# A change to a kernel

A Trainium2 kernel in raw Bass. Each change is traced through the code before it is run; then its result is given, and at the end why.

## The inputs

From the reference program:

~~~python
kernel_name = 'mk_hybrid_d2_jaxref_r8_736aa7'
~~~

The reference program's inputs, by name, type and shape:

~~~text
L0_attn_a_x: float32 [8, 256, 128]
L0_attn_a_W_q: float32 [64, 128]
L0_attn_a_W_k: float32 [64, 128]
L0_attn_a_W_v: float32 [1024, 128]
L0_attn_a_W_nudge: float32 [16, 4, 4]
L0_attn_a_chamber_bonus: float32 [16, 16]
L0_attn_a_W_out: float32 [128, 1024]
L0_attn_a_simple_roots: float32 [4, 4]
L0_attn_b_Wq: float32 [128, 1024]
L0_attn_b_Wk: float32 [128, 512]
L0_attn_b_Wv: float32 [128, 512]
L0_attn_b_Wo: float32 [1024, 128]
L0_ffn_W1: float32 [8, 128, 512]
L0_ffn_b1: float32 [8, 512]
L0_ffn_W2: float32 [8, 512, 128]
L0_ffn_b2: float32 [8, 128]
L0_ffn_Wr: float32 [128, 8]
L0_ffn_br: float32 [8]
L1_attn_a_b: float32 [256, 256]
L1_attn_a_Wqkv: float32 [128, 384]
L1_attn_a_bqkv: float32 [384]
L1_attn_a_Wout: float32 [128, 128]
L1_attn_a_bout: float32 [128]
L1_attn_b_ln_w: float32 [128]
L1_attn_b_ln_b: float32 [128]
L1_attn_b_Wq: float32 [128, 128]
L1_attn_b_Wk: float32 [128, 128]
L1_attn_b_Wv: float32 [128, 256]
L1_attn_b_conv_q: float32 [128, 4]
L1_attn_b_conv_k: float32 [128, 4]
L1_attn_b_conv_v: float32 [256, 4]
L1_attn_b_Wb: float32 [128, 4]
L1_attn_b_Wa: float32 [128, 4]
L1_attn_b_A_log: float32 [4]
L1_attn_b_dt_bias: float32 [4]
L1_attn_b_Wg: float32 [128, 256]
L1_attn_b_norm_w: float32 [64]
L1_attn_b_Wo: float32 [256, 128]
L1_ffn_w_gate: float32 [352, 128]
L1_ffn_w_up: float32 [352, 128]
L1_ffn_w_down: float32 [128, 352]
~~~

## The kernel

This version passes the check below. Parts that the changes do not touch are left out, as marked.

~~~python
from contextlib import ExitStack
import numpy as np
import concourse.bass as bass
from concourse import mybir
from concourse.alu_op_type import AluOpType as ALU
F32 = mybir.dt.float32
BF16 = mybir.dt.bfloat16
I32 = mybir.dt.int32
U32 = mybir.dt.uint32
ACT = mybir.ActivationFunctionType
AX = mybir.AxisListType.X
P = 128
D = 128
B, T = 8, 256
NT = B * T // P
TB = T // P
# ... lines 17 to 44 left out
def rsqrt_refined(link, nc, r, root, x, tmp, last=None):
# ... lines 46 to 59 left out
        block = ctx.enter_context(nc.Block())
        @block.sync
        def _(sp):
            sp.dma_start(g.x[:], dram["x"].rearrange("(n p) d -> p n d", p=P)).then_inc(g.x_loaded, 16)
            for name, tile, src in g.loads:
                if name not in g.groups:
                    continue
                sp.dma_start(tile, src).then_inc(g.loaded[name], 16)
# ... lines 68 to 85 left out
        def _(dve):
            dve.wait_ge(made, 9)
            nc.vector.tensor_copy(g.iota[:], g.iota_i[:, 0:32]).then_inc(made, 1)
def norm_block(nc, g, name, src, dst, dstT, gain=None, shift=None):
    GROUP = 4
    with ExitStack() as ctx:
# ... lines 92 to 99 left out
        block = ctx.enter_context(nc.Block())
        @block.vector
        def _(dve):
            dve.wait_ge(g.x_loaded, 16)
            for n in range(NT):
                nc.vector.bn_stats(stats[:, n, :], src[:, n, :]).then_inc(chain, 1)
            dve.wait_ge(chain, NT)
            for n in range(NT):
                nc.vector.bn_aggr(moments[:, n, :], stats[:, n, :]).then_inc(chain, 1)
            dve.wait_ge(chain, 2 * NT)
            nc.vector.tensor_scalar(var_eps[:], moments[:, :, 1], EPS, None, ALU.add).then_inc(var_ready, 1)
            dve.wait_ge(rstd_ready, 1)
            for n in range(NT):
                nc.vector.tensor_scalar(dst[:, n, :], src[:, n, :], moments[:, n, 0:1], rstd[:, n:n + 1],
                                        ALU.subtract, ALU.mult).then_inc(normed, 1)
        @block.gpsimd
        def _(pool):
            pool.wait_ge(var_ready, 1)
            nc.gpsimd.tensor_tensor(rstd[:], var_eps[:], g.neg_half[:, 0:NT], ALU.pow).then_inc(rstd_ready, 1)
        if dstT is not None:
            @block.tensor
            def _(pe):
                for n in range(NT):
                    pe.wait_ge(normed, n + 1)
                    nc.tensor.transpose(tp[:, n // GROUP, n % GROUP * P:n % GROUP * P + P], dst[:, n, :],
                                        g.ident[:]).then_inc(turned, 1)
            @block.scalar
            def _(act):
                if gain is not None:
                    act.wait_ge(g.loaded["L1b"], 16 * g.n_loads["L1b"])
                for c in range(NT // GROUP):
                    act.wait_ge(turned, GROUP * (c + 1))
                    nc.scalar.activation(dstT[:, c * GROUP * P:(c + 1) * GROUP * P], tp[:, c, :], ACT.Identity,
                                         scale=1.0 if gain is None else gain,
                                         bias=0.0 if shift is None else shift).then_inc(stored, 1)
                act.wait_ge(stored, NT // GROUP)
E_, F_ = 8, 512
NS = NT + E_ - 1
FC = F_ // P
def route_block(nc, g, r):
    with ExitStack() as ctx:
# ... lines 141 to 145 left out
        mx = s.sb("mx", [P, NT])
# ... lines 147 to 161 left out
        shift = s.sb("shift", [P, E_])
# ... lines 163 to 169 left out
        block = ctx.enter_context(nc.Block())
        @block.tensor
        def _(pe):
            pe.wait_ge(g.loaded["moe"], 16 * g.n_loads["moe"])
            for n in range(NT):
                ins = nc.tensor.matmul(lg[:, n, :], lhsT=g.xnT[:, n * P:(n + 1) * P], rhs=g.Wr[:],
                                       start=True, stop=True)
            ins.then_inc(logits_ready, 1)
            pe.wait_ge(onehot_ready, 1)
            nc.tensor.matmul(pre[:], lhsT=g.strict[:], rhs=oh[:], start=True, stop=True)
            nc.tensor.matmul(tot[:], lhsT=g.ones[:], rhs=oh[:], start=True, stop=True).then_inc(counts_ready, 1)
        @block.scalar
        def _(act):
            act.wait_ge(centred, 1)
            nc.scalar.activation(ex[:], first[:], ACT.Exp).then_inc(exps_ready, 1)
        @block.vector
        def _(dve):
# ... lines 187 to 192 left out
            link(nc.vector.tensor_reduce(mx[:], L[:], AX, ALU.max))
            mxb = mx[:].unsqueeze(2).to_broadcast([P, NT, E_])
# ... lines 195 to 214 left out
            link(nc.vector.scalar_tensor_tensor(shift[:], tstart[:], float(P), cumx[:, :, 0], ALU.mult, ALU.subtract))
            link(nc.vector.tensor_tensor(base[:], cumx[:], shift[:].unsqueeze(2).to_broadcast([P, E_, NT]), ALU.add))
# ... lines 217 to 225 left out
def experts_block(nc, g, r):
    with ExitStack() as ctx:
# ... lines 228 to 243 left out
        block = ctx.enter_context(nc.Block())
# ... lines 245 to 247 left out
        def _(pool):
            if r.tag == "0":
                nc.gpsimd.memset(xs[:], 0.0).then_inc(zeroed, 1)
                pool.wait_ge(zeroed, 1)
                pool.dma_start(g.sorted_x.rearrange("(n p) d -> p n d", p=P), xs[:]).then_inc(scattered, 16)
                pool.wait_ge(scattered, 16)
            z = 16 if r.tag == "0" else 0
            for n in range(NT):
                pool.indirect_dma_start(out=g.sorted_x, out_offset=bass.IndirectOffsetOnAxis(ap=r.slot[:, n:n + 1], axis=0),
                                        in_=g.xn[:, n, :], in_offset=None).then_inc(scattered, 16)
            pool.wait_ge(y_out, 16 * NS)
            for n in range(NT):
                pool.indirect_dma_start(out=yg[:, n, :], out_offset=None, in_=g.sorted_y,
                                        in_offset=bass.IndirectOffsetOnAxis(ap=r.slot[:, n:n + 1], axis=0)
                                        ).then_inc(gathered, 16)
        @block.sync
        def _(sp):
            z = 16 if r.tag == "0" else 0
            sp.wait_ge(scattered, 16 * NT + z)
            for k, (a, c) in enumerate(parts):
                sp.dma_start(xs[:, a:c, :], g.sorted_x.rearrange("(n p) d -> p n d", p=P)[:, a:c, :]).then_inc(sorted_in, 16)
            for j in range(NS):
                sp.wait_ge(y_biased, j + 1)
                sp.dma_start(g.sorted_y[j * P:(j + 1) * P, :], ys[:, j, :]).then_inc(y_out, 16)
# ... lines 272 to 307 left out
        def _(act):
            for j in range(NS):
                act.wait_ge(hb_ready, j + 1)
                if j >= 2:
                    act.wait_ge(h_turned, j - 1)
                nc.scalar.activation(h[:, j % 2, :], hb[:, j % 2, :], ACT.Gelu).then_inc(gelu_ready, 1)
                act.wait_ge(h_turned, j + 1)
                if j >= 2:
                    act.wait_ge(y_ready, j - 1)
                nc.scalar.activation(hT[:, j % 2, :, :].rearrange("p c k -> p (c k)"), ps_t[:, j % 2, :], ACT.Copy).then_inc(hT_ready, 1)
# ... lines 318 to 357 left out
H_, DH, DV = 16, 4, 64
GR = 4
HG = H_ // GR
def chamber_prepare_block(nc, g, a):
    HD = H_ * DH
    with ExitStack() as ctx:
# ... lines 364 to 382 left out
        block = ctx.enter_context(nc.Block())
# ... lines 384 to 411 left out
        def _(act):
            act.wait_ge(qk_ready, 1)
            nc.scalar.activation(square[:].rearrange("p n c -> p (n c)"), pq[:].rearrange("p a b -> p (a b)"), ACT.Square).then_inc(squared, 1)
            act.wait_ge(n2_ready, 1)
            nc.scalar.activation(root[:], norm2[:], ACT.Sqrt).then_inc(rn_ready, 1)
            for c in range(4):
                act.wait_ge(turned, 4 * (c + 1))
                nc.scalar.activation(qkT[:, 4 * c:4 * c + 4, :].rearrange("p n c -> p (n c)"), pt[:, c, :], ACT.Copy).then_inc(qkT_ready, 1)
            act.wait_ge(nudged, 1)
            nc.scalar.activation(square[:, :, 0:HD], pqv[:, :, 0:HD], ACT.Square).then_inc(squared, 1)
            nc.scalar.activation(sig[:].rearrange("p (n h) r -> p n (h r)", n=NT), pqv[:, :, HD:2 * HD], ACT.Sigmoid, scale=3.0).then_inc(sigmoid_ready, 1)
            act.wait_ge(n2_ready, 2)
            nc.scalar.activation(root[:, 0:NT * H_], norm2[:, 0:NT * H_], ACT.Sqrt).then_inc(rn_ready, 1)
        @block.vector
        def _(dve):
# ... lines 427 to 466 left out
            by_tile = lambda m: m[:, :, 0].rearrange("p (b j h) -> p b j h", b=B, j=TB)
# ... lines 468 to 472 left out
            nc.vector.tensor_scalar(a.negmax[:].rearrange("p (b j) h -> p j b h", j=TB),
                                    pt[:, 1, 0:T].rearrange("p (j b h) -> p j b h", j=TB, b=B), -1.0, None, ALU.mult).then_inc(done, 1)
# ... lines 475 to 477 left out
def chamber_attention_block(nc, g, a):
# ... lines 479 to 481 left out
    with ExitStack() as ctx:
        s = Scope(nc, ctx, "cha")
        SR = 3
# ... lines 485 to 488 left out
        pr = s.sb("pr", [P, SR, T + P])
        rden = s.sb("rden", [P, 2, TB, 2])
        o = s.sb("o", [P, 2, TB, H_ * DV])
        oT = s.sb("oT", [P, 8, T])
        ps_s = s.ps("ps_s", [P, SR, 512])
        o_banks = s.ps("ps_o", [P, 2, 512])
        ps_o = [o_banks[:, k, 0:TB * 2 * (DV + 1)].rearrange("p (j h v) -> p j h v", j=TB, h=2) for k in range(2)]
# ... lines 496 to 498 left out
        (zeroed, widened, w_turned, w_stored, v_ready, v_stored, scored, expd, masked, summed, o_ready,
         o_turned, o_stored, proj, added, chain, kept, split_ready) = map(s.sem, (
             "zeroed", "widened", "w_turned", "w_stored", "v_ready", "v_stored", "scored", "expd", "masked", "summed",
             "o_ready", "o_turned", "o_stored", "proj", "added", "chain", "kept", "split_ready"))
        block = ctx.enter_context(nc.Block())
# ... lines 504 to 508 left out
        def _(pool):
# ... lines 510 to 515 left out
            def widen(b):
                if b >= 2:
                    pool.wait_ge(w_turned, NW * (b - 1))
                bonus = a.bonus3[:].rearrange("p k (j b h) -> p j h k b", j=TB, b=B)
                negmax = a.negmax3[:].rearrange("p k (b j h) -> p j h k b", j=TB, b=B)
# ... lines 521 to 524 left out
            for b in range(B):
                for h in range(H_):
                    i = b * H_ + h
                    pool.wait_ge(expd, i + 1)
                    diag = pr[:, i % SR, :].rearrange("p (a c) -> p a c", c=P)[:, 0:3:2, :]
                    nc.gpsimd.affine_select(out=diag, in_=diag, compare_op=ALU.is_ge, fill=0.0, base=0,
                                            pattern=[[0, 2], [1, P]], channel_multiplier=-1).then_inc(masked, 1)
                if b + 2 < B:
                    widen(b + 2)
        @block.tensor
        def _(pe):
            def prepare(b):
# ... lines 537 to 572 left out
            def values(b, h):
# ... lines 574 to 581 left out
                p = pr[:, i % SR, :]
                out = ps_o[k % 2][:, :, h % 2, :]
                nc.tensor.matmul(out[:, 0], lhsT=p[:, 0:P], rhs=V[:, b % 2, 0, h, :], start=True, stop=True)
                nc.tensor.matmul(out[:, 1], lhsT=p[:, P:T], rhs=V[:, b % 2, 0, h, :], start=True, stop=False)
                nc.tensor.matmul(out[:, 1], lhsT=p[:, T:T + P], rhs=V[:, b % 2, 1, h, :], start=False, stop=True).then_inc(summed, 1)
            def project(b):
                pe.wait_ge(o_ready, PAIRS * (b + 1))
                for j in range(TB):
                    for c in range(2):
                        i = NO * b + 2 * j + c
                        if i % 2 == 0:
                            pe.wait_ge(w_stored, NW * min(b + 2, B))
# ... lines 594 to 599 left out
                for j in range(TB):
                    pe.wait_ge(o_stored, NO * b + 2 * j + 2)
                    pe.wait_ge(v_stored, NV * min(b + 2, B))
                    if b or j:
                        pe.wait_ge(added, TB * b + j)
                    for c in range(8):
                        ins = nc.tensor.matmul(ps_v[:, 0:D], lhsT=oT[:, c, j * P:(j + 1) * P], rhs=g.Wao[:, c, :],
                                               start=(c == 0), stop=(c == 7))
                    ins.then_inc(proj, 1)
            prepare(0)
            for b in range(B):
# ... lines 611 to 615 left out
                if b + 1 < B:
                    prepare(b + 1)
                project(b)
        @block.scalar
        def _(act):
            def prepare(b):
                for i in range(NW * b, NW * b + NW):
                    act.wait_ge(w_turned, i + 1)
                    qk, j = divmod(i % NW, TB)
                    if b >= 2 and i % NW == 0:
                        act.wait_ge(scored, H_ * (b - 1))
                    nc.scalar.activation(wideT[:, b % 2, qk, :, j * P:(j + 1) * P], ps_t[:, i % 2, :].rearrange("p (t c) -> p t c", t=HG),
                                         ACT.Copy).then_inc(w_stored, 1)
                for i in range(NV * b, NV * b + NV):
                    j, c = divmod(i % NV, 2)
                    act.wait_ge(v_ready, i + 1)
                    if b >= 2 and i % NV == 0:
                        act.wait_ge(summed, H_ * (b - 1))
                    nc.scalar.activation(V[:, b % 2, j, 8 * c:8 * c + 8, 0:DV], ps_v[:].rearrange("p (h v) -> p h v", v=DV),
                                         ACT.Copy).then_inc(v_stored, 1)
            prepare(0)
            for b in range(B):
                for h in range(H_):
                    i = b * H_ + h
                    act.wait_ge(scored, i + 1)
                    if i >= SR:
                        act.wait_ge(summed, i - SR + 1)
                    nc.scalar.activation(pr[:, i % SR, :], ps_s[:, i % SR, 0:T + P], ACT.Exp).then_inc(expd, 1)
                if b + 1 < B:
                    prepare(b + 1)
                for i in range(NO * b, NO * b + NO):
                    j, c = divmod(i % NO, 2)
                    act.wait_ge(o_turned, i + 1)
                    if b and i % NO == 0:
                        act.wait_ge(proj, TB * b)
                    nc.scalar.activation(oT[:, 4 * c:4 * c + 4, j * P:(j + 1) * P],
                                         ps_t[:, i % 2, :].rearrange("p (q c) -> p q c", q=4), ACT.Copy).then_inc(o_stored, 1)
        @block.vector
        def _(dve):
# ... lines 655 to 675 left out
                            link.issue(nc.vector.tensor_tensor(source(rest[:], qk), source(src, qk), rows(qk, groups)[:, :, :, 0, :], ALU.subtract))
                        link.settle()
                        src = rest[:]
            dve.wait_ge(zeroed, 3)
            split_qk(0)
            split_qk(1)
            for b in range(B):
                if b and b + 1 < B:
                    split_qk(b + 1)
                for pair in range(PAIRS):
                    k = b * PAIRS + pair
                    dve.wait_ge(summed, 2 * (k + 1))
                    if b >= 2 and pair == 0:
                        dve.wait_ge(o_turned, NO * (b - 1))
                    link(nc.vector.reciprocal(rden[:, k % 2], ps_o[k % 2][:, :, :, DV]))
                    nc.vector.tensor_tensor(o[:, b % 2, :, pair * 2 * DV:(pair + 1) * 2 * DV].rearrange("p j (h v) -> p j h v", v=DV),
                                            ps_o[k % 2][:, :, :, 0:DV], rden[:, k % 2].unsqueeze(3).to_broadcast([P, TB, 2, DV]),
                                            ALU.mult).then_inc(o_ready, 1)
                for j in range(TB):
                    dve.wait_ge(proj, TB * b + j + 1)
                    n = b * TB + j
                    nc.vector.tensor_tensor(g.x[:, n, :], ps_v[:, 0:D], g.x[:, n, :], ALU.add).then_inc(added, 1)
def chamber_attention(nc, g):
    with ExitStack() as ctx:
        s = Scope(nc, ctx, "ch")
        norm_block(nc, g, "chln", g.x, g.xn, g.xnT)
        a = type("Chamber", (), {})()
        a.qk = g.xn
        a.bonus = s.sb("bonus", [P, TB, B, H_])
        a.negmax = s.sb("negmax", [P, NT, H_])
        a.bonus3 = s.sb("bonus3", [P, 3, NT * H_], BF16)
        a.negmax3 = s.sb("negmax3", [P, 3, NT * H_], BF16)
        chamber_prepare_block(nc, g, a)
        chamber_attention_block(nc, g, a)
def attention_block(nc, g, tag, heads, kv_heads, causal, w):
    with ExitStack() as ctx:
        s = Scope(nc, ctx, "at" + tag)
        NQK = heads + kv_heads
        BK = (NQK + 1) // 2
        VW = kv_heads * D
        C0 = P if causal else T
# ... lines 717 to 723 stand in the diff
        pr = s.sb("pr", [P, 2, 2 * T])
        prT = s.sb("prT", [P, 2, 2 * T])
        oT = s.sb("oT", [P, 2, heads, T])
        mx = s.sb("mx", [P, 2, TB])
        negm = s.sb("negm", [P, 2, TB])
        total = s.sb("total", [P, 2, TB])
        inv = s.sb("inv", [P, 2, TB])
        ps_q = s.ps("ps_q", [P, 512])
        ps_v = s.ps("ps_v", [P, 512])
        ps_s = s.ps("ps_s", [P, 2, 512])
        ps_p = s.ps("ps_p", [P, 2, 512])
        ps_o = s.ps("ps_o", [P, 2, 512])
        (qk_made, rotated, qk_ready, v_made, v_ready, scored, maxed, expd, inverted, scaled, p_turned,
         pT_ready, summed, oT_ready, proj, added, chain) = map(s.sem, (
             "qk_made", "rotated", "qk_ready", "v_made", "v_ready", "scored", "maxed", "expd", "inverted", "scaled",
# ... lines 739 to 751 stand in the diff
                    for u in range(2 * c, min(2 * c + 2, NQK)):
# ... lines 753 to 759 stand in the diff
                    if b >= NBUF and j == 0:
                        pe.wait_ge(added, TB * (b - NBUF + 1))
                    nc.tensor.matmul(ps_v[:, 0:VW], lhsT=g.xnT[:, n * P:(n + 1) * P], rhs=w.v, start=True, stop=True).then_inc(v_made, 1)
            def scores(i):
                b, h = divmod(i, heads)
                if h == 0:
                    pe.wait_ge(qk_ready, BK * (b + 1))
                if i >= 2:
                    pe.wait_ge(expd, i - 1)
                k = heads + h * kv_heads // heads
                for j in range(TB):
                    out = ps_s[:, i % 2, span(j)]
                    ins = nc.tensor.matmul(out, lhsT=qkT[:, b % NBUF, h, j * P:(j + 1) * P],
                                           rhs=qkT[:, b % NBUF, k, 0:out.shape[1]], start=True, stop=not causal)
                    if causal:
                        ins = nc.tensor.matmul(ps_s[:, i % 2, span(j).stop - P:span(j).stop], lhsT=g.ident_b[:], rhs=g.mask_b[:],
                                               start=False, stop=True)
                ins.then_inc(scored, 1)
            def turn(i):
                pe.wait_ge(scaled, i + 1)
                if i >= 2:
                    pe.wait_ge(pT_ready, i - 1)
                for m, (j, k) in enumerate(blocks):
                    ins = nc.tensor.transpose(ps_p[:, i % 2, m * P:(m + 1) * P],
                                              pr[:, i % 2, span(j)][:, k * P:(k + 1) * P], g.ident[:])
                ins.then_inc(p_turned, 1)
            def values(i):
                b, h = divmod(i, heads)
                if h == 0:
                    pe.wait_ge(v_ready, TB * (b + 1))
                pe.wait_ge(pT_ready, i + 1)
                if i >= 2:
                    pe.wait_ge(oT_ready, i - 1)
                kv = h * kv_heads // heads
                v = [V[:, b % NBUF, j, kv * D:(kv + 1) * D] for j in range(TB)]
                nc.tensor.matmul(ps_o[:, i % 2, 0:T], lhsT=v[0], rhs=prT[:, i % 2, 0:T], start=True, stop=False)
                late = P if causal else 0
                nc.tensor.matmul(ps_o[:, i % 2, late:T], lhsT=v[1], rhs=prT[:, i % 2, T:T + T - late],
                                 start=False, stop=True).then_inc(summed, 1)
            def project(b):
                pe.wait_ge(oT_ready, heads * (b + 1))
                pe.wait_ge(v_ready, TB * min(b + NBUF, B))
                for j in range(TB):
                    if b or j:
                        pe.wait_ge(added, TB * b + j)
                    for h in range(heads):
# ... lines 806 to 843 stand in the diff
                if i < N:
# ... lines 845 to 851 stand in the diff
                    ins.then_inc(expd, 1)
                if i >= 1:
                    k = i - 1
                    act.wait_ge(p_turned, k + 1)
                    if k >= 2:
# ... lines 857 to 868 stand in the diff
                    src = ps_q[:, 0:u * T].rearrange("p (u t) -> p u t", u=u)
                    if w.rope:
                        if i >= 2:
                            dve.wait_ge(qk_ready, i - 1)
                        cos, sin = (m[:].unsqueeze(1).to_broadcast([P, u, T]) for m in (g.cosT, g.sinT))
                        half = P // 2
                        dst = [part[:, i % 2, m, 0:u * T].rearrange("p (u t) -> p u t", u=u) for m in range(2)]
                        nc.vector.tensor_tensor(dst[0], src, cos, ALU.mult)
                        nc.vector.tensor_tensor(dst[1][0:half], src[half:P], sin[half:P], ALU.mult)
                        nc.vector.tensor_tensor(dst[1][half:P], src[0:half], sin[0:half], ALU.mult).then_inc(rotated, 1)
                    else:
                        if b >= NBUF and c == 0:
                            dve.wait_ge(scored, heads * (b - NBUF + 1))
                        for v in range(u):
# ... lines 883 to 889 stand in the diff
                        dve.wait_ge(summed, heads * (b - NBUF + 1))
                    if w.v_bias is None:
# ... lines 892 to 899 stand in the diff
                        dve.wait_ge(expd, i - 1)
                    for j in range(TB):
                        ins = nc.vector.tensor_reduce(mx[:, i % 2, j:j + 1], ps_s[:, i % 2, span(j)], AX, ALU.max)
# ... lines 903 to 908 stand in the diff
                    nc.vector.reciprocal(inv[:, i % 2, :], total[:, i % 2, :]).then_inc(inverted, 1)
                if 2 <= i < N + 2:
                    k = i - 2
                    b, h = divmod(k, heads)
                    dve.wait_ge(summed, k + 1)
                    if b >= 2 and h == 0:
                        dve.wait_ge(proj, TB * (b - 1))
                    nc.vector.tensor_copy(oT[:, b % 2, h, :], ps_o[:, k % 2, 0:T]).then_inc(oT_ready, 1)
                    if h == heads - 1:
                        for j in range(TB):
                            n = b * TB + j
                            dve.wait_ge(proj, n + 1)
# ... lines 921 to 928 stand in the diff
QB = 16
ROUND = 1.5 * 2.0 ** 22
EXPONENT = 0x7F800000
BELOW = 1.0 - 2.0 ** -22
def quantise_scales(dve_link, nc, src, amax, scale, inv):
    dve_link(nc.vector.tensor_reduce(amax, src, AX, ALU.max, apply_absolute_value=True))
    dve_link(nc.vector.tensor_scalar(scale, amax, 1.0 / 6.0, 1e-12, ALU.mult, ALU.max))
    dve_link(nc.vector.reciprocal(inv, scale))
    dve_link(nc.vector.tensor_scalar(inv, inv, BELOW, None, ALU.mult))
def quantise_round(dve_link, nc, src, inv, unit, magic):
    shape = list(src.shape)
    dve_link(nc.vector.tensor_tensor(unit, src, inv.unsqueeze(len(shape) - 1).to_broadcast(shape), ALU.mult))
    dve_link(nc.vector.tensor_scalar(magic.bitcast(I32), unit.bitcast(I32), EXPONENT, None, ALU.bitwise_and))
    dve_link(nc.vector.tensor_scalar(magic, magic, 1.0, ROUND, ALU.max, ALU.mult))
    dve_link(nc.vector.tensor_tensor(unit, unit, magic, ALU.add))
    return nc.vector.tensor_tensor(unit, unit, magic, ALU.subtract)
def ffn_weights_block(nc, g):
    W = 6 * P + IP
    with ExitStack() as ctx:
        s = Scope(nc, ctx, "ffw")
        raw = s.sb("raw", [P, W])
        unit = s.sb("unit", [P, W])
        magic = s.sb("magic", [P, W])
        amax = s.sb("amax", [P, W // QB])
        scale = s.sb("scale", [P, W // QB])
        inv = s.sb("inv", [P, W // QB])
        tp = s.ps("tp", [P, 3, 512])
        cleared, loaded, chain, quantised, turned = map(s.sem, ("cleared", "loaded", "chain", "quantised", "turned"))
        block = ctx.enter_context(nc.Block())
        LAST = I_ - 2 * P
        @block.gpsimd
        def _(pool):
            nc.gpsimd.memset(raw[:], 0.0).then_inc(cleared, 1)
        @block.sync
        def _(sp):
            sp.wait_ge(cleared, 1)
            for m, src in enumerate((g.dram["L1_ffn_w_gate"], g.dram["L1_ffn_w_up"])):
                dst = raw[:, m * 3 * P:(m + 1) * 3 * P].rearrange("p (c k) -> p c k", c=3)
                sp.dma_start(dst[:, 0:2, :], src[0:2 * P, :].rearrange("(c p) k -> p c k", p=P)).then_inc(loaded, 16)
                sp.dma_start(dst[0:LAST, 2, :], src[2 * P:I_, :]).then_inc(loaded, 16)
            sp.dma_start(raw[:, 6 * P:6 * P + I_], g.dram["L1_ffn_w_down"]).then_inc(loaded, 16)
        @block.vector
        def _(dve):
            link = Chain(dve, chain)
            dve.wait_ge(loaded, 5 * 16)
            b3 = lambda m: m[:].rearrange("p (b q) -> p b q", q=QB)
            quantise_scales(link, nc, b3(raw), amax[:], scale[:], inv[:])
            link(quantise_round(link, nc, b3(raw), inv[:], b3(unit), b3(magic)))
            nc.vector.tensor_tensor(b3(unit), b3(unit), scale[:].unsqueeze(2).to_broadcast([P, W // QB, QB]),
                                    ALU.mult).then_inc(quantised, 1)
        @block.tensor
        def _(pe):
            pe.wait_ge(quantised, 1)
            for m in range(3):
                for c in range(3):
                    ins = nc.tensor.transpose(tp[:, m, c * P:(c + 1) * P], unit[:, (3 * m + c) * P:(3 * m + c + 1) * P], g.ident[:])
                ins.then_inc(turned, 1)
        @block.scalar
        def _(act):
            act.wait_ge(turned, 3)
            for m in range(2):
                nc.scalar.activation(g.wguT[:, m * I_:(m + 1) * I_], tp[:, m, 0:I_], ACT.Copy)
            nc.scalar.activation(g.wdT[:].rearrange("p c n -> p (c n)"), tp[:, 2, 0:IP], ACT.Copy)
def ffn_block(nc, g, tag):
    with ExitStack() as ctx:
        s = Scope(nc, ctx, "ff" + tag)
        NB = D // QB
# ... lines 996 to 1000 left out
        scale = s.sb("scale", [P, NT, NB])
        inv = s.sb("inv", [P, NT, NB])
# ... lines 1003 to 1020 left out
        block = ctx.enter_context(nc.Block())
        hb = lambda m: m.rearrange("p (b q) -> p b q", q=QB)
        @block.gpsimd
        def _(pool):
            nc.gpsimd.memset(h[:], 0.0).then_inc(padded, 1)
            for n in range(NT):
                pool.wait_ge(rounded, n + 1)
                if n >= 2:
                    pool.wait_ge(h_turned, n - 1)
                nc.gpsimd.tensor_tensor(hb(hq[:, n % 2, :]), hb(hunit[:, n % 2, :]),
                                        hscale[:, n % 2, :].unsqueeze(2).to_broadcast([P, HB, QB]), ALU.mult).then_inc(hq_ready, 1)
# ... lines 1032 to 1064 left out
        def _(act):
            def x_in(n):
# ... lines 1067 to 1069 left out
                nc.scalar.activation(xqT[:, n % 2, :], ps_x[:, 0:P], ACT.Copy).then_inc(x_stored, 1)
            x_in(0)
            for n in range(NT):
# ... lines 1073 to 1081 left out
                nc.scalar.activation(hqT[:, n % 2, :, :].rearrange("p c k -> p (c k)"), ps_t[:, n % 2, 0:IP], ACT.Copy).then_inc(h_stored, 1)
        @block.vector
        def _(dve):
# ... lines 1085 to 1087 left out
            for k in range(2):
                r = slice(k * HALF, (k + 1) * HALF)
                quantise_scales(link, nc, b4(g.xn[:, r, :]), f2(amax[:, r]), f2(scale[:, r]), f2(inv[:, r]))
                link(quantise_round(link, nc, b4(g.xn[:, r, :]), f2(inv[:, r]), b4(unit[:, r]), b4(magic[:, r])))
                nc.vector.tensor_tensor(b4(unit[:, r]), b4(unit[:, r]), f2(scale[:, r]).unsqueeze(2).to_broadcast([P, HALF * NB, QB]),
# ... lines 1093 to 1109 left out
VC = DH_ * HV_
def delta_project_block(nc, g, d):
    with ExitStack() as ctx:
# ... lines 1113 to 1123 left out
        block = ctx.enter_context(nc.Block())
        @block.gpsimd
        def _(pool):
            nc.gpsimd.memset(padded[:], 0.0).then_inc(zeroed, 1)
        @block.tensor
        def _(pe):
            pe.wait_ge(g.loaded["L1b"], 16 * g.n_loads["L1b"])
            for m in range(STEPS + 1):
                if m < STEPS:
                    c, k = divmod(m, NT // GROUP)
# ... lines 1134 to 1152 left out
        def _(act):
            act.wait_ge(zeroed, 1)
            for m in range(STEPS + 1):
                if m < STEPS:
# ... lines 1157 to 1159 left out
                    nc.scalar.activation(padded[:, m % 2, :, KC - 1:], ps_a[:, m % 2, :].rearrange("p (b t) -> p b t", b=2),
                                         ACT.Copy).then_inc(stored, 1)
                if m >= 1:
                    c, k = divmod(m - 1, NT // GROUP)
# ... lines 1164 to 1167 left out
            for n in range(NT):
                act.wait_ge(gate_made, n + 1)
                nc.scalar.activation(d.gate[:, n, :], ps_g[:, n % 2, 0:VC], ACT.Silu).then_inc(gate_kept, 1)
                nc.scalar.activation(d.logits[:, n, :], ps_g[:, n % 2, VC:VC + 2 * DH_], ACT.Copy).then_inc(gate_kept, 1)
# ... lines 1172 to 1189 left out
def delta_decay_block(nc, g, d):
    with ExitStack() as ctx:
# ... lines 1192 to 1212 left out
        block = ctx.enter_context(nc.Block())
        by_head = lambda m: m.rearrange("p n (h k) -> p (n h) k", k=HK_)
        @block.scalar
        def _(act):
            act.wait_ge(g.loaded["L1b"], 16 * g.n_loads["L1b"])
            nc.scalar.activation(rate[:], d.A_log[:], ACT.Exp).then_inc(rate_ready, 1)
            act.wait_ge(abs_ready, 1)
            nc.scalar.activation(u[:], az[:], ACT.Exp, scale=-1.0).then_inc(exp_ready, 1)
            for m, src in enumerate((d.q, d.k)):
                if m:
                    act.wait_ge(summed2, m)
                nc.scalar.activation(square[:], src[:], ACT.Square).then_inc(squared, 1)
            act.wait_ge(exponent_ready, 1)
            nc.scalar.activation(decay[:], poly[:], ACT.Exp, scale=-1.0).then_inc(decay_ready, 1)
            nc.scalar.activation(d.beta[:], d.logits[:, :, 0:DH_], ACT.Sigmoid).then_inc(beta_ready, 1)
        @block.gpsimd
        def _(pool):
            pool.wait_ge(norm_ready, 1)
            nc.gpsimd.tensor_tensor(rnorm[:], norm2[:], g.neg_half[:, 0:2 * NH].rearrange("p (a b) -> p a b", a=2), ALU.pow).then_inc(rn_ready, 1)
        @block.tensor
        def _(pe):
            pe.wait_ge(decay_ready, 1)
            nc.tensor.transpose(ps_a[0:NH, 0:P], decay[:].rearrange("p n h -> p (n h)"), g.ident[:]).then_inc(turned, 1)
            pe.wait_ge(pT_ready, 1)
            nc.tensor.transpose(ps_p[:, 0:NH], pT[:], g.ident[0:NH, 0:NH]).then_inc(p_turned, 1)
        @block.sync
        def _(sp):
            sp.wait_ge(row_ready, 1)
            sp.dma_start(g.decay_rows.rearrange("(a b) -> a b", b=P), aT[:]).then_inc(row_out, 16)
            sp.wait_ge(row_out, 16)
# ... lines 1243 to 1283 left out
def delta_rule_block(nc, g, d):
    LEVELS = 7
    SEQS = NT // 2
    with ExitStack() as ctx:
        s = Scope(nc, ctx, "dlr")
        W = DH_ * P
# ... lines 1290 to 1310 left out
        ps_o = s.ps("ps_o", [P, 2, VC])
# ... lines 1312 to 1318 left out
        block = ctx.enter_context(nc.Block())
# ... lines 1320 to 1331 left out
        def _(sp):
            for n in range(NT):
                if n >= 4:
                    sp.wait_ge(scanned, n - 3)
                rows = g.decay_rows[n * W:(n + 1) * W].rearrange("(o a) -> o a", o=1)
                sp.dma_start(spread[:, n % 4, :], rows.broadcast_to([P, W])).then_inc(spread_in[n % 4], 16)
        @block.gpsimd
        def _(pool):
# ... lines 1340 to 1343 left out
            for n in range(NT):
                p, c = divmod(n, 2)
# ... lines 1346 to 1355 left out
        def _(pe):
            def turn(n):
                p, c = divmod(n, 2)
# ... lines 1359 to 1365 left out
            def product(n, m):
                p, c = divmod(n, 2)
# ... lines 1368 to 1371 left out
            def turn_first(n):
                p, c = divmod(n, 2)
# ... lines 1374 to 1416 left out
            def output(r, c):
# ... lines 1418 to 1423 left out
                for h in range(DH_):
                    v = slice(h * HV_, (h + 1) * HV_)
                    ins = nc.tensor.matmul(ps_o[:, 0, v], lhsT=AT[:, r % 2, c, h, :], rhs=U[:, c, v], start=True, stop=True)
                if c:
                    ins.then_inc(o_made, 1)
                else:
                    pe.wait_ge(kd_ready, r + 1)
                    nc.tensor.matmul(ps_o[:, 1, :], lhsT=kd[:, r % 2, :], rhs=U[:, c, :], start=True, stop=True).then_inc(s_made, 1)
            def read_state(r):
# ... lines 1433 to 1437 left out
                nc.tensor.matmul(ps_o[:, 1, :], lhsT=T3[:, r % 2, 1, 0, :], rhs=flat(S[:]), start=True, stop=True).then_inc(kq_made, 1)
            for step in range(SEQS + 2):
                p, q, r = step, step - 1, step - 2
                prepare, invert, finish = p < SEQS, 0 <= q < SEQS, r >= 0
                for lvl in range(1, LEVELS):
# ... lines 1443 to 1451 left out
                    if prepare and lvl == 1:
                        turn(2 * p)
                    if prepare and lvl in (3, 4):
                        product(2 * p + lvl - 3, 0)
                    if prepare and lvl == 5:
                        turn_first(2 * p)
                    if prepare and lvl == 6:
# ... lines 1459 to 1466 left out
                    if prepare and lvl == 2:
                        turn(2 * p + 1)
                    if prepare and lvl in (3, 4):
                        product(2 * p + lvl - 3, 1)
        @block.scalar
        def _(act):
            def keep_turned(n):
                p, c = divmod(n, 2)
# ... lines 1475 to 1477 left out
                nc.scalar.activation(T3[:, p % 2, c].rearrange("p a t -> p (a t)"), ps_t[:, 0:3 * P], ACT.Copy).then_inc(t3_ready, 1)
            def keep_first(n):
                p, c = divmod(n, 2)
                act.wait_ge(m0_turned, n + 1)
                nc.scalar.activation(flat(M(p, c)), ps_t[:], ACT.Copy).then_inc(m0_ready, 1)
            def keep_below(q, lvl, c):
# ... lines 1484 to 1486 left out
                nc.scalar.activation(halves4(X[:, c, lvl - 1], lvl, 0),
                                     halves4(ps_x[:, c, :].rearrange("p (h t) -> p h t", h=DH_), lvl, 0), ACT.Copy).then_inc(x_ready, 1)
            def keep_solved(r, c):
                act.wait_ge(u_made, 2 * r + c + 1)
                nc.scalar.activation(U[:, c, :], ps_u[:, 0, :], ACT.Copy).then_inc(u_ready, 1)
            for step in range(SEQS + 2):
                p, q, r = step, step - 1, step - 2
                prepare, invert, finish = p < SEQS, 0 <= q < SEQS, r >= 0
                for lvl in range(1, LEVELS):
# ... lines 1496 to 1502 left out
                    if prepare and lvl == 1:
                        keep_turned(2 * p)
                    if prepare and lvl == 2:
                        keep_turned(2 * p + 1)
                    if prepare and lvl == 5:
                        keep_first(2 * p)
                    if prepare and lvl == 6:
                        keep_first(2 * p + 1)
        @block.vector
        def _(dve):
# ... lines 1513 to 1516 left out
            def scan(n):
                p, c = divmod(n, 2)
# ... lines 1519 to 1527 left out
            def select(n):
                p, c = divmod(n, 2)
# ... lines 1530 to 1535 left out
            def decay(n):
                p, c = divmod(n, 2)
# ... lines 1538 to 1545 left out
            def first(n):
                p, c = divmod(n, 2)
# ... lines 1548 to 1562 left out
            def state(r):
                dve.wait_ge(s_made, r + 1)
                nc.vector.tensor_tensor(S[:], by(ps_o[:, 1, :]), row_mask.to_broadcast([P, DH_, HV_]), ALU.mult).then_inc(s_ready, 1)
                nc.vector.tensor_copy(d.o[:, 2 * r, :], ps_o[:, 0, :]).then_inc(o_ready, 1)
            def right_side(r):
# ... lines 1568 to 1572 left out
                nc.vector.tensor_tensor(by(from_state[:, 1, :]), by(ps_o[:, 1, :]), since, ALU.mult).then_inc(q_read, 1)
            def output(r):
                dve.wait_ge(q_read, r + 1)
                dve.wait_ge(o_made, r + 1)
                nc.vector.tensor_tensor(d.o[:, 2 * r + 1, :], ps_o[:, 0, :], from_state[:, 1, :], ALU.add).then_inc(o_ready, 1)
            for step in range(SEQS + 2):
                p, q, r = step, step - 1, step - 2
                prepare, invert, finish = p < SEQS, 0 <= q < SEQS, r >= 0
                for lvl in range(1, LEVELS):
# ... lines 1582 to 1590 left out
                    if prepare and lvl == 1:
                        scan(2 * p)
                        select(2 * p)
                    if prepare and lvl == 2:
                        scan(2 * p + 1)
                        select(2 * p + 1)
                    if prepare and lvl == 3:
                        decay(2 * p)
                    if prepare and lvl == 4:
                        decay(2 * p + 1)
                        first(2 * p)
                    if prepare and lvl == 5:
                        first(2 * p + 1)
def delta_output_block(nc, g, d):
    G4 = 4
    with ExitStack() as ctx:
# ... lines 1607 to 1609 left out
        inv = s.sb("inv", [P, NT, DH_])
        oT = s.sb("oT", [P, 2, 2 * P])
# ... lines 1612 to 1615 left out
        block = ctx.enter_context(nc.Block())
        NG = NT // G4
        @block.scalar
        def _(act):
            for k in range(NG):
                if k:
                    act.wait_ge(reduced, k)
                nc.scalar.activation(square[:], d.o[:, k * G4:(k + 1) * G4, :], ACT.Square).then_inc(squared, 1)
            for n in range(NT):
                act.wait_ge(turned, n + 1)
                if n >= 2:
                    act.wait_ge(made, n - 1)
                nc.scalar.activation(oT[:, n % 2, :], ps_t[:, n % 2, 0:2 * P], ACT.Copy).then_inc(stored, 1)
        @block.gpsimd
        def _(pool):
            pool.wait_ge(mean_ready, 1)
            nc.gpsimd.tensor_tensor(inv[:], mean[:], g.neg_half[:, 0:NT * DH_].rearrange("p (n h) -> p n h", h=DH_), ALU.pow).then_inc(inv_ready, 1)
        @block.tensor
        def _(pe):
            for n in range(NT + 1):
# ... lines 1636 to 1642 left out
                if n >= 1:
# ... lines 1644 to 1647 left out
                    for c in range(2):
                        ins = nc.tensor.matmul(ps_y[:, i % 2, 0:D], lhsT=oT[:, i % 2, c * P:(c + 1) * P], rhs=d.w_o[:, c, :],
# ... lines 1650 to 1652 left out
        def _(dve):
# ... lines 1654 to 1666 left out
            for k in range(NG):
                r = slice(k * G4, (k + 1) * G4)
                o = hv(d.o[:, r, :])
                link(nc.vector.tensor_tensor(o, o, inv[:, r, :].rearrange("p n h -> p (n h)").unsqueeze(2).to_broadcast([P, G4 * DH_, HV_]), ALU.mult))
# ... lines 1671 to 1674 left out
def delta(nc, g, w):
    with ExitStack() as ctx:
# ... lines 1677 to 1686 left out
        with ExitStack() as inner:
            s2 = Scope(nc, inner, "dlx")
            x2 = s2.sb("x2", [P, NT, D])
            norm_block(nc, g, "dln2", g.xn, x2, g.xnT, gain=d.ln_w[:], shift=d.ln_b[:])
# ... lines 1691 to 1698 left out
        block = ctx.enter_context(nc.Block())
        @block.sync
        def _(sp):
            sp.dma_start(out.rearrange("(n p) d -> p n d", p=P), g.x[:]).then_inc(g.stored, 16)
            sp.wait_ge(g.stored, 16)
def build(nc, dram, out):
    with ExitStack() as ctx:
# ... lines 1706 to 1729 left out
        w1.group, w1.rope, w1.shift = "L1a", False, float(B)
# ... lines 1731 to 1793 left out
        w0.group, w0.rope, w0.shift, w0.v_bias, w0.o_bias = "L0b", True, 0.0, None, None
# ... lines 1795 to 1830 left out
def kernel(**inputs):
# ... lines 1832 to 1877 left out
    return r.results[0]["out_dram"].reshape(B, T, D)
~~~

## The check

Each version is built for the chip and then run in the instruction-level simulator with its race detector on. The run must end, and the outputs must be finite and agree with the reference within bounds. A version can fail by a data race, a semaphore race, a deadlock, NaN or inf, wrong values, a read of memory that it has not written, or a refusal by the build. The simulator fills memory that was never written with NaN and refuses most reads of bytes that still belong to an earlier tile.

## Change 1, to the kernel above

~~~diff
--- before.py
+++ after.py
@@ -717,7 +717,8 @@
         SW = C0 + T
         blocks = [(0, 0), (1, 0), (1, 1)] if causal else [(0, 0), (1, 0), (0, 1), (1, 1)]
         scale = float(D) ** -0.5
-        NBUF, LEAD = (2, 2) if heads > 2 else (3, 0)
+        NBUF = 2 if heads > 1 else 3
+        UNITS = BK + TB
         qkT = s.sb("qkT", [P, NBUF, NQK, T])
         part = s.sb("part", [P, 2, 2, 2 * T])
         V = s.sb("V", [P, NBUF, TB, VW])
@@ -739,13 +740,17 @@
              "p_turned", "pT_ready", "summed", "oT_ready", "proj", "added", "chain"))
         block = ctx.enter_context(nc.Block())
         N = B * heads
-        ahead = lambda b: b + 1
+        def units(i):
+            b, h = divmod(i, heads)
+            if b + 1 >= B:
+                return []
+            return [(b + 1, u) for u in range(h * UNITS // heads, (h + 1) * UNITS // heads)]
         span = lambda j: slice(0, C0) if j == 0 else slice(C0, SW)
         @block.tensor
         def _(pe):
             pe.wait_ge(g.loaded[w.group], 16 * g.n_loads[w.group])
-            def prepare(b):
-                for c in range(BK):
+            def prepare(b, c):
+                if c < BK:
                     i = b * BK + c
                     if i:
                         pe.wait_ge(rotated, i)
@@ -753,7 +758,8 @@
                         ins = nc.tensor.matmul(ps_q[:, u % 2 * T:(u % 2 + 1) * T], lhsT=w.qk[:, u * D:(u + 1) * D],
                                                rhs=g.xnT[:, b * T:(b + 1) * T], start=True, stop=True)
                     ins.then_inc(qk_made, 1)
-                for j in range(TB):
+                else:
+                    j = c - BK
                     n = b * TB + j
                     if n:
                         pe.wait_ge(v_ready, n)
@@ -806,38 +812,30 @@
                         ins = nc.tensor.matmul(ps_v[:, 0:D], lhsT=oT[:, b % 2, h, j * P:(j + 1) * P], rhs=w.o[:, h * D:(h + 1) * D],
                                                start=(h == 0), stop=(h == heads - 1))
                     ins.then_inc(proj, 1)
-            prepare(0)
+            for c in range(UNITS):
+                prepare(0, c)
             for i in range(N + 2):
                 if i < N:
                     scores(i)
+                    for b, c in units(i):
+                        prepare(b, c)
                 if 1 <= i < N + 1:
                     turn(i - 1)
                 if i >= 2:
                     values(i - 2)
                     if (i - 1) % heads == 0:
                         project((i - 1) // heads - 1)
-                if i >= LEAD and (i - LEAD) % heads == 0 and ahead((i - LEAD) // heads) < B:
-                    prepare(ahead((i - LEAD) // heads))
-        @block.gpsimd
-        def _(pool):
-            def prepare(b):
-                for c in range(BK):
-                    i = b * BK + c
+        if w.rope:
+            @block.gpsimd
+            def _(pool):
+                for i in range(B * BK):
+                    b, c = divmod(i, BK)
                     pool.wait_ge(rotated, i + 1)
                     if b >= NBUF and c == 0:
                         pool.wait_ge(scored, heads * (b - NBUF + 1))
                     u = min(2, NQK - 2 * c)
                     nc.gpsimd.tensor_tensor(qkT[:, b % NBUF, 2 * c:2 * c + u, :].rearrange("p u t -> p (u t)"),
                                             part[:, i % 2, 0, 0:u * T], part[:, i % 2, 1, 0:u * T], ALU.add).then_inc(qk_ready, 1)
-            if w.rope:
-                prepare(0)
-            for i in range(N):
-                pool.wait_ge(inverted, i + 1)
-                for j in range(TB):
-                    ins = nc.gpsimd.tensor_scalar(pr[:, i % 2, span(j)], pr[:, i % 2, span(j)], inv[:, i % 2, j:j + 1], None, ALU.mult)
-                ins.then_inc(scaled, 1)
-                if w.rope and i >= LEAD and (i - LEAD) % heads == 0 and ahead((i - LEAD) // heads) < B:
-                    prepare(ahead((i - LEAD) // heads))
         @block.scalar
         def _(act):
             for i in range(N + 1):
@@ -845,7 +843,6 @@
                     act.wait_ge(maxed, i + 1)
                     if i >= 2:
                         act.wait_ge(p_turned, i - 1)
-                        act.wait_ge(inverted, i - 1)
                     for j in range(TB):
                         ins = nc.scalar.activation(pr[:, i % 2, span(j)], ps_s[:, i % 2, span(j)], ACT.Exp,
                                                    bias=negm[:, i % 2, j:j + 1], scale=scale, accum_out=total[:, i % 2, j:j + 1])
@@ -857,12 +854,17 @@
                         act.wait_ge(summed, k - 1)
                     n = len(blocks) * P
                     nc.scalar.activation(prT[:, k % 2, 0:n], ps_p[:, k % 2, 0:n], ACT.Copy).then_inc(pT_ready, 1)
+                if i < N:
+                    act.wait_ge(inverted, i + 1)
+                    for j in range(TB):
+                        ins = nc.scalar.activation(pr[:, i % 2, span(j)], pr[:, i % 2, span(j)], ACT.Copy, scale=inv[:, i % 2, j:j + 1])
+                    ins.then_inc(scaled, 1)
         @block.vector
         def _(dve):
             dve.wait_ge(g.loaded[w.group], 16 * g.n_loads[w.group])
             link = Chain(dve, chain)
-            def prepare(b):
-                for c in range(BK):
+            def prepare(b, c):
+                if c < BK:
                     i = b * BK + c
                     u = min(2, NQK - 2 * c)
                     dve.wait_ge(qk_made, i + 1)
@@ -883,7 +885,8 @@
                             ins = nc.vector.tensor_scalar(qkT[:, b % NBUF, 2 * c + v, :], src[:, v], w.qk_bias[:, 2 * c + v:2 * c + v + 1], None, ALU.add)
                         ins.then_inc(rotated, 1)
                         nc.vector.tensor_copy(part[:, 0, 0, 0:1], g.ones[:, 0:1]).then_inc(qk_ready, 1)
-                for j in range(TB):
+                else:
+                    j = c - BK
                     n = b * TB + j
                     dve.wait_ge(v_made, n + 1)
                     if b >= NBUF and j == 0:
@@ -892,8 +895,9 @@
                         nc.vector.tensor_copy(V[:, b % NBUF, j, :], ps_v[:, 0:VW]).then_inc(v_ready, 1)
                     else:
                         nc.vector.tensor_tensor(V[:, b % NBUF, j, :], ps_v[:, 0:VW], w.v_bias, ALU.add).then_inc(v_ready, 1)
-            prepare(0)
-            for i in range(N + 3):
+            for c in range(UNITS):
+                prepare(0, c)
+            for i in range(N + 2):
                 if i < N:
                     dve.wait_ge(scored, i + 1)
                     if i >= 2:
@@ -903,6 +907,8 @@
                     link(ins)
                     link(nc.vector.tensor_scalar(negm[:, i % 2, :], mx[:, i % 2, :], -scale, -w.shift, ALU.mult, ALU.add))
                     nc.vector.tensor_scalar(negm[:, i % 2, :], negm[:, i % 2, :], w.shift, None, ALU.add).then_inc(maxed, 1)
+                    for b, c in units(i):
+                        prepare(b, c)
                     dve.wait_ge(expd, i + 1)
                     if i >= 2:
                         dve.wait_ge(scaled, i - 1)
@@ -921,8 +927,6 @@
                             if w.o_bias is not None:
                                 link(nc.vector.tensor_tensor(g.x[:, n, :], g.x[:, n, :], w.o_bias, ALU.add))
                             nc.vector.tensor_tensor(g.x[:, n, :], ps_v[:, 0:D], g.x[:, n, :], ALU.add).then_inc(added, 1)
-                if i >= LEAD and (i - LEAD) % heads == 0 and ahead((i - LEAD) // heads) < B:
-                    prepare(ahead((i - LEAD) // heads))
 I_ = 352
 IP = 384
 IC = IP // P
~~~

### Trace

1. The hunks of `attention_block`, in order.
 - H1: `NBUF, LEAD` becomes `NBUF = 2 if heads > 1 else 3`; `UNITS = BK + TB` is new. It sizes `qkT` and `V`.
 - H2: `ahead` goes and `units(i)` comes. PE `prepare(b)` becomes `prepare(b, c)`: `c < BK` is a query/key unit into `ps_q`.
 - H3: the `else` unit is V tile `j = c - BK` into `ps_v`.
 - H4: PE calls units after `scores(i)`, before `turn`, `values` and `project`. GpSimd keeps only the rope add, under `if w.rope`; its scaling of `pr` leaves.
 - H5: ACT drops `act.wait_ge(inverted, i - 1)` before the exp.
 - H6: ACT gains the scaling of `pr` by `inv`, incrementing `scaled`. DVE `prepare` takes `(b, c)`.
 - H7: the DVE V part becomes the `else` branch.
 - H8: DVE starts with all units of batch 0; its loop is `N + 2`.
 - H9: DVE runs units after `maxed`, before `expd`.
 - H10: the old late call of `prepare` on DVE goes.

2. Unit ranges. The slices from `h * UNITS // heads` to `(h + 1) * UNITS // heads` tile 0..UNITS-1 once per batch. PE and DVE call the same function at the same i, so the orders of `qk_made` and `v_made` agree. With TB = 2, 4 heads and 2 kv heads: NQK 6, BK 3, UNITS 5; h = 0 has unit 0, h = 1 unit 1, h = 2 unit 2, h = 3 units 3 and 4. With 1 head and 1 kv head: NQK 2, BK 1, UNITS 3, all at h = 0. Every batch is complete before its scores.

3. The moved scaling on ACT. Is `pr` ready? `act.wait_ge(inverted, i + 1)` follows DVE's reciprocal, itself behind `dve.wait_ge(expd, i + 1)`, so both exps have completed and `total` and `inv` are written. Is the operand legal? ScalarE takes a `[128,1]` scale pointer, and Copy with operand scale computes the product; the Trainium skill's ScalarE page gives scale and bias as immediates or per-partition pointers. Whether the builder takes it for Copy is not shown. `inv` slot reuse waits on `dve.wait_ge(scaled, i - 1)`.

4. The removed `inverted` wait. Could exp(i) overwrite `total[:, i % 2]` before reciprocal(i-2) reads it? ACT at trip i-2 has already waited for `inverted` i-1 in its new tail, so the order stands. The `pr` slot's other reader, turn(i-2), is covered by `act.wait_ge(p_turned, i - 1)`.

5. ACT/PE cycle through the scaling? At trip i ACT waits `p_turned` i, from turn(i-1), which waits `scaled` i; that is given at ACT trip i-1. There is no cycle in it.

6. Now PE waits inside the moved units. The V unit keeps `if b >= NBUF and j == 0:` `pe.wait_ge(added, TB * (b - NBUF + 1))`. `added` rises only on DVE after `dve.wait_ge(proj, n + 1)`, and `proj` only in PE's `project`. Does the needed `project` precede the unit in PE's queue? `project(b)` runs at i = heads*(b+1)+1, since `(i - 1) % heads == 0`, and now after the units of the same trip.

7. Four heads, NBUF 2. V of batch 2 falls at h = 3 of batch 1, i = 7, and waits `added >= 2`. `project(0)` ran at i = 5. DVE's adds for batch 0 run at its trip i = 5 (k = 3, h = heads-1), before its units of trip 7. A middle batch: V of batch 5 at i = 19 waits `added >= 8`, and `project(3)` is at i = 17. At the end `units` returns an empty list for the last batch, and `project(7)` waits `v_ready >= 16`, all made. This shape runs through.

8. One head, NBUF 3. Trip i prepares batch i+1. At i = 0 batch 1 and at i = 1 batch 2, both below NBUF, so no `added` wait applies. At i = 2: `scores(2)`, then batch 3: its query/key unit, then V j = 0 waits `v_ready >= 6` (met by batches 0 to 2) and `added >= TB * 1 = 2`. `project(0)` is at this same i = 2, after the units. `added` is 0, and PE is in order on its waits. PE therefore stands for ever.

9. Could another instruction lift `added`? DVE at trip 2 is also before its k = 0 part: its V unit waits `v_made >= 7`, which that same blocked PE matmul would give; behind it is `dve.wait_ge(summed, heads * (b - NBUF + 1))` = 1, from `values(0)`, also after the units on PE. ACT gets no way past `inverted` 3. Nothing frees the cycle.

10. Two heads, NBUF 2 (previously 3). With NQK 3 or 4, BK 2, UNITS 4: h = 1 holds units 2 and 3, the V units. At i = 3 (batch 1, h = 1), V of batch 2 waits `added >= 2`, and `project(0)` comes at i = 3 after it. The same cycle closes. The removed code prepared after `project` within the trip, with three buffers, which is why the wait could be met there.

11. Which head counts are used? The lines that call `attention_block` are left out. The expression `2 if heads > 1 else 3` has a branch that serves a block of one head, and the old `heads > 2` had one that serves a block of one or two heads; both those counts lock. A block of four heads alone would not.

12. Other places. Rope: GpSimd waits `rotated`, and at `b >= NBUF` also `scored, heads * (b - NBUF + 1)`, fed by earlier trips. `part` reuse still has `dve.wait_ge(qk_ready, i - 1)`. With no rope, GpSimd has no block in this scope, and `qk_ready` comes from DVE. DVE's `N + 2` trips reach k = N-1, the last output copy.

13. Weighing. The data hazards around `pr`, `inv` and `total` close with printed waits. The risk left open for a build refusal is small. The fault is the V unit's `added` wait, now ahead of the `project` that feeds it in PE's own queue: certain on every schedule for a block of one or two heads, which the buffer choice points to. The forecast is a deadlock.

Verdict before the run: it deadlocks (chance of passing: 10 in 100).

### Result

The version deadlocked.

~~~text
DeadlockException: Deadlock detected!
simulate(): machine quiescent with 24 timeline(s) still parked — deadlock:
  Core 0: PE waits for DVE, DVE waits for PE.
  Core 0: PE is stuck at I-13050 (Matmult, kernel.py:768): at1_added (Sem122) is 0 and must be >= 2. DVE I-13380 (TensorTensor, kernel.py:929) would add 1, but comes 7 in
~~~

## Trying a fix

Steps 8 to 10 found it: PE I-13050 waits `at1_added` at least 2, now 0, while DVE I-13380, which would raise it, comes 7 further on (the message is cut there). Buffers must span the lag: four for one head, three for two; both waits follow `NBUF`.

~~~diff
--- before.py
+++ after.py
@@ -718,5 +718,5 @@
         blocks = [(0, 0), (1, 0), (1, 1)] if causal else [(0, 0), (1, 0), (0, 1), (1, 1)]
         scale = float(D) ** -0.5
-        NBUF = 2 if heads > 1 else 3
+        NBUF = {1: 4, 2: 3}.get(heads, 2)
         UNITS = BK + TB
         qkT = s.sb("qkT", [P, NBUF, NQK, T])
~~~

With one head, batch 4 waits for `project(0)` one trip earlier; with two heads, batch 3 does likewise. The same `NBUF` keeps `v_ready` and `added` matched, so `ps_v` is never overwritten early. A fourth buffer for one head costs 3 KiB per partition if the tiles are float32, and the left-out allocations hide the total. Later hazards of the moved scaling may still show, though its waits close in the printed code. A pass is likely. Chance of passing: 87 in 100.

The patched version passed the check.

The pass confirms `NBUF` for the head counts that the left-out calls use, not each dictionary entry; the patched version was not run on a chip. With two heads "likewise" is wrong: batch 3's V unit is at i = 5, `project(0)` at i = 3, two trips earlier. "Buffers must span the lag" holds only while the units keep their place. The patch cures the cycle; it gives up SBUF and the two-head cut to two buffers.

## Why change 1 failed

The rule comes from the code: no wait may precede, in its own queue, the work that feeds it. With one head this asks b - NBUF + 2 < b - 1, so `NBUF` above 3; with two heads it asks for `NBUF` above 2. The wait `pe.wait_ge(v_ready, TB * min(b + NBUF, B))` in `project` bounds it from above: with one head and `NBUF` 5, `project(0)` at i = 2 would wait for batch 4, whose V units come at i = 3; with two heads and `NBUF` 4, it would wait at i = 3 for batch 3, whose V units come at i = 5. So 4 and 3 are the only values that run through with this placement. Before the change `prepare` stood behind `project` within the trip. A chip would hang too: the Trainium skill's hang page lists unsatisfiable semaphore waits as a cause.

The trace in hindsight. The forecast was right. Steps 8 and 9 decided it, and the message confirms the PE and DVE cycle. Step 10's two-head arithmetic also recounts correctly and gives the same bound, so the message does not tell the two counts apart; nor does the pass, since the patch mends both. Step 11 rested on left-out calls and inferred a small head count from the buffer choice; the result settles that `at1` locks. The doubt in step 3 about a Copy with operand scale is settled for this check: the patched version keeps that line and passes. Step 9 is loose on ACT: with one head ACT already stops at `p_turned` 2, since `turn(1)` stands behind PE's units, and does not reach its wait for `inverted` 3; the conclusion holds.

To carry over. When units of a software pipeline move earlier within a trip, check each buffer-reuse wait at every head count in use, from the first reused buffer on, and confirm on both queues that the work feeding it is issued earlier.
